# A change to a kernel

A Trainium2 kernel in Tile. Each change is traced through the code before it is run; then its result is given, and at the end why.

## The inputs

The reference program's inputs, by name, type and shape:

~~~text
x: float32 [4, 512, 512]
ctx_512: float32 [4, 512, 128]
g_xattn: float32 [2]
g_ffn: float32 [2]
L0_xattn_Wq: float32 [128, 128]
L0_xattn_Wk: float32 [128, 128]
L0_xattn_gamma_raw: float32 []
L0_ffn_router_w: float32 [512, 8]
L0_ffn_w_gate: float32 [8, 512, 256]
L0_ffn_w_up: float32 [8, 512, 256]
L0_ffn_w_down: float32 [8, 256, 512]
L0_ffn_sw_gate: float32 [512, 512]
L0_ffn_sw_up: float32 [512, 512]
L0_ffn_sw_down: float32 [512, 512]
L1_xattn_W_k: float32 [128, 128]
L1_xattn_b_k: float32 [128]
L1_xattn_ln_gamma: float32 [512]
L1_xattn_ln_beta: float32 [512]
L1_ffn_ln1_w: float32 [512]
L1_ffn_ln2_w: float32 [512]
L1_ffn_Wq: float32 [512, 512]
L1_ffn_Wk: float32 [512, 512]
L1_ffn_Wv: float32 [512, 512]
L1_ffn_Wo: float32 [512, 512]
L1_ffn_A: float32 [512, 16]
L1_ffn_B: float32 [16, 2048]
L1_ffn_W_in_base: float32 [2048, 512]
L1_ffn_W_up_base: float32 [2048, 512]
L1_ffn_W_down: float32 [512, 2048]
~~~

## The kernel

This version passes the check below. Parts that the changes do not touch are left out, as marked.

~~~python
from contextlib import ExitStack
import concourse.bass as bass
import concourse.tile as tile
from concourse import mybir
from concourse.masks import make_identity
from concourse._compat import with_exitstack
F32 = mybir.dt.float32
FR = mybir.dt.float32r
BF16 = mybir.dt.bfloat16
I32 = mybir.dt.int32
AF = mybir.ActivationFunctionType
ALU = mybir.AluOpType
AX = mybir.AxisListType
PSUM = bass.MemoryType.PSUM
DRAM = bass.MemoryType.DRAM
DVE = mybir.EngineType.DVE
FMAX = 3.4028234663852886e38
BIG = 3.0e38
BELOW = -(2.0**118)
NB = 4
S = 512
D = 512
C = 128
TT = S // 128
DC = D // 128
NT = NB * TT
E = 8
HE = 256
CAP = 576
LATE = 4
SOON = 256
FAR = 1.0e6
TOPK = int(512 * 0.3)
FF = 2048
NCH = FF // 128
G = 2
R = 16
NH = 16
HD = 32
SIM0 = 1.0 / (32.0**0.5 * 4.0)
SIM1 = 512.0**-0.5
QSCALE = 1.0 / HD**0.5
MID = TOPK - 4.5
GAINS = (1.0, 0.7, 0.45, 0.35)
SH_NOW = (4, 2, 2, 2)
SPLITS = (0, 0, 0, 8)
SPLITS_B = 2
EARLY = 5
PX = PN = PR = 0
ZN_V = True
XWP = (2, 1, 1, 1)
LOW_P = 0
PUTS = (2, 2, 2, 2)
WARM = 9
HOLD = ('weights', 'keys', 'stats', 'mask', 'search')
PW = 0
HLO = ()
VPV = False
YA = False
NP = (0, 0, 0, 0)
PRE = True
HSG = ()
PLAN = [
# ... lines 64 to 111 left out
def flamingo_kernel(ctx: ExitStack, tc: tile.TileContext, t: dict, out: bass.AP):
    nc = tc.nc
    def pool(stack, name, space=None, side=None):
        kw = {"space": space} if space is not None else {}
        return stack.enter_context(tc.tile_pool(name=name, bufs=1, side=side, reuse_waits="tile", **kw))
    const = pool(ctx, "const")
    small = pool(ctx, "small")
    dram = pool(ctx, "dram", DRAM)
    ppool = pool(ctx, "ppool")
    def page(k, name, dt=F32):
        return ppool.tile([128, DC, S], dt, tag=f"P{k}", name=name)
    def f32(ap):
        return ap.bitcast(F32)
    def split(raw, hi, lo, eng, eng2=None):
        if eng is nc.gpsimd:
            eng.tensor_scalar(hi, raw, 1.0, 0.0, ALU.mult, ALU.add)
        elif eng is nc.scalar:
            eng.copy(hi, raw)
        else:
            eng.tensor_copy(hi, raw)
        return (eng2 or eng).tensor_tensor(lo, raw, f32(hi), ALU.subtract)
    def mm3(ps, lhs, rhs, n, start=True, stop=True):
        i, last = 0, 3 * n - 1
        for k in range(n):
            (lh, ll), (rh, rl) = lhs(k), rhs(k)
            for a, b in ((lh, rh), (lh, rl), (ll, rh)):
                nc.tensor.matmul(ps, lhsT=a, rhs=b, start=start and i == 0, stop=stop and i == last)
                i += 1
    wq0 = const.tile([128, 2, C], F32, name="wq0")
    nc.sync.dma_start(wq0[:, 0], t["l0_wqT"])
    nc.scalar.dma_start(wq0[:, 1], t["l0_wkT"])
    sc = const.tile([128, 5], F32, name="sc")
# ... lines 144 to 146 left out
    ln1w = const.tile([128, DC], F32, name="ln1w")
    ln2w = const.tile([128, DC], F32, name="ln2w")
# ... lines 149 to 152 left out
    ident = const.tile([128, 128], F32, name="ident")
    make_identity(nc, ident)
    ones_b = const.tile([128, 128], BF16, name="ones_b")
    nc.gpsimd.memset(ones_b, 1.0)
    tri_b = const.tile([128, 128], BF16, name="tri_b")
# ... lines 158 to 160 left out
        pattern=[[1, 128]], channel_multiplier=-1,
    )
    iota8 = const.tile([128, 8], F32, name="iota8")
    for j in range(8):
        nc.gpsimd.memset(iota8[:, j : j + 1], float(j))
    mhalf = const.tile([128, 2 * TT], F32, name="mhalf")
    nc.gpsimd.memset(mhalf, -0.5)
    th = const.tile([128, 4], F32, name="th")
    nc.scalar.activation(th, sc[:, 0:4], AF.Tanh)
    gm = const.tile([128, 1], F32, name="gm")
# ... lines 171 to 173 left out
    ca = const.tile([128, 1], F32, name="ca")
    nc.vector.tensor_scalar(ca, gm, -1.0, 1.0, ALU.mult, ALU.add)
    nc.vector.tensor_tensor(ca, ca, g_x0, ALU.mult)
    gh, ghm = (const.tile([128, 1], F32, name=n) for n in ("gh", "ghm"))
    nc.vector.tensor_scalar(gh, g_f0, 0.5, None, ALU.mult)
    nc.vector.tensor_scalar(ghm, g_f0, -0.5, None, ALU.mult)
    cb = const.tile([128, 1], F32, name="cb")
    nc.vector.scalar_tensor_tensor(cb, gm, 0.25, g_x0, ALU.mult, ALU.mult)
    def row_stats(b, name):
        mv = small.tile([128, TT, 2], F32, tag="mv", bufs=2, name=f"mv_{name}")
        for i in range(TT):
            st = small.tile([128, 6], F32, tag="st", bufs=4, name=f"st_{name}_{i}")
            nc.vector.bn_stats(st, x[b][:, i, :])
            nc.vector.bn_aggr(mv[:, i, :], st)
        return mv
    def rsqrt(v, name, steps=3):
        n = v.shape[1]
        r = small.tile([128, n], F32, tag=f"rs{n}", bufs=4, name=f"rs_{name}")
        u = small.tile([128, n], F32, tag=f"rq_u{n}", bufs=2, name=f"rq_u_{name}")
        half = small.tile([128, n], I32, tag=f"rq_h{n}", bufs=2, name=f"rq_h_{name}")
        nc.vector.tensor_scalar(half, v.bitcast(I32), 1, None, ALU.logical_shift_right)
        nc.vector.tensor_scalar(r.bitcast(I32), half, -1.0, 1597463007.0, ALU.mult, ALU.add)
        for _ in range(steps):
            nc.vector.tensor_tensor(u, r, r, ALU.mult)
            nc.vector.scalar_tensor_tensor(u, u, -0.5, v, ALU.mult, ALU.mult)
            nc.vector.scalar_tensor_tensor(r, u, 1.5, r, ALU.add, ALU.mult)
        return r
    def rstd(mv, terms, name):
        n = len(terms)
        v = small.tile([128, 2 * TT], F32, tag="rp_v", bufs=2, name=f"rp_v_{name}")[:, 0 : n * TT]
        for k, (a, b) in enumerate(terms):
            nc.gpsimd.tensor_scalar(v[:, k * TT : (k + 1) * TT], mv[:, :, 1], a, b, ALU.mult, ALU.add)
        r = small.tile([128, 2 * TT], F32, tag="rp_r", bufs=2, name=f"rp_r_{name}")[:, 0 : n * TT]
        nc.gpsimd.tensor_tensor(r, v, mhalf[:, 0 : n * TT], ALU.pow)
        return r
    def minus_mean(mv, r, name):
        o = small.tile([128, TT], F32, tag="off", bufs=4, name=f"off_{name}")
        nc.gpsimd.tensor_tensor(o, mv[:, :, 0], r, ALU.mult)
        nc.gpsimd.tensor_scalar(o, o, -1.0, 0.0, ALU.mult, ALU.add)
        return o
    zg = dram.tile([E * CAP, D], F32, name="zg")
    yg = dram.tile([E * CAP, D], F32, name="yg")
    zd = dram.tile([NB * S, D], F32, name="zd")
    fb = dram.tile([NB * S, D], F32, name="fb")
    wqk = dram.tile([2, 2, 128, DC, D], F32, name="wqk")
    awd = dram.tile([2, 128, DC, 272], F32, name="awd")
    qk_d = dram.tile([NB, 4, 2, 2, 128, S], F32, name="qk_d")
    mT_d = dram.tile([NB, 64, S], F32, name="mT_d")
    wff = dram.tile([NCH, 128, 2, 3, 512], F32, name="wff")
    b_d = dram.tile([64, FF], F32, name="b_d")
    kv_d = dram.tile([NB, 128, 2, S], F32, name="kv_d")
    hr_d = dram.tile([NB, 2, 128, DC, S], F32, name="hr_d")
    xr_d = dram.tile([NB, 128, TT, D], F32, name="xr_d")
    rows_g = const.tile([128, NB, TT, 2], I32, name="rows_g")
    w2 = const.tile([128, NB, TT, 2], F32, name="w2")
    beyond_w = const.tile([128, NB, TT, E], F32, name="beyond_w")
    seen = const.tile([128, E], BF16, name="seen")
    nc.gpsimd.memset(seen, 0.0)
    past = const.tile([128, 1], F32, name="past")
    nc.gpsimd.memset(past, 0.0)
    def load_ff(n, k, raw):
        if k < 2:
            nc.sync.dma_start(raw, t[("W_inT", "W_upT")[k]][:, :, n * 128 : (n + 1) * 128])
            for c in range(DC):
                nc.scalar.mul(raw[:, c], raw[:, c], ln2w[:, c : c + 1])
        else:
            nc.sync.dma_start(raw.rearrange("p c n -> p (c n)"), t["W_dnT"][:, n])
        return raw.rearrange("p c n -> p (c n)")
    def split_ff(n, k, pl, stage, tag, bufs):
        raw = load_ff(n, k, stage(f"wff_{n}_{k}", [128, DC, 128]))
        hl = pl.tile([128, 2, 512], FR, tag=tag, bufs=bufs, name=f"wffs_{n}_{k}")
        split(raw, hl[:, 0], hl[:, 1], nc.gpsimd)
        nc.sync.dma_start(wff[n, :, :, k], f32(hl))
    later = [(split_ff, n, k) for n in range(EARLY) for k in range(3)]
    def halve(n, pl, stage, tag="whl", bufs=2):
        for f, *args in later[:n]:
            f(*args, pl, stage, tag, bufs)
        del later[:n]
    sw_ = ExitStack()
    if True:
        pw = pool(sw_, "pw")
        def wpage(name, shape, dt=FR):
            return pw.tile(shape, dt, tag="W", bufs=12, name=name)
        def stage(name, shape):
            return pw.tile(shape, F32, tag="wr", bufs=3, name=name)
# ... lines 259 to 261 left out
        def ps_tile(name, tag="ps"):
            return psa.tile([128, 512], F32, tag=tag, bufs=2, name=name)
        far = pa.tile([128, S], BF16, tag="junka", name="far")
        nc.vector.memset(far, 0.0)
        bad32 = pa.tile([128, 32], F32, name="bad32")
        nc.vector.memset(bad32, 0.0)
        ctx_of, of_batch, so_of, mark = {}, {}, {}, {}
        def load_ctx0(b):
            ctx_of[b] = pa.tile([128, S], F32, tag="ctxT", bufs=2, name=f"ctxT_{b}")
            nc.sync.dma_start(ctx_of[b], t["ctxT"][b])
        load_ctx0(0)
        load_ctx0(1)
        warm = psa.tile([128, 512], F32, tag="gu", bufs=2, name="warm")
        for _ in range(WARM):
# ... lines 276 to 278 left out
        wk1T = pa.tile([128, C], F32, name="wk1T")
        nc.sync.dma_start(wk1T, t["l1_wkT"])
        bk_col = pa.tile([128, 1], F32, name="bk_col")
        nc.sync.dma_start(bk_col, t["b_k"].rearrange("(d o) -> d o", o=1))
        bk_row = pa.tile([128, C], F32, name="bk_row")
        nc.sync.dma_start(bk_row, t["b_k"].partition_broadcast(128))
        rw = pa.tile([128, DC, E], F32, name="rw")
        nc.sync.dma_start(rw, t["router_w"])
        rw2 = [pa.tile([128, DC, 72], FR, name=f"rw2_{h}") for h in range(2)]
# ... lines 288 to 292 left out
        def prepare_weights():
            wo = [wpage(f"wo_{c}", [128, 2, D], F32) for c in range(2)]
            wv = [wpage(f"wv_{c}", [128, 2, D], F32) for c in range(2)]
            a_raw = pa.tile([128, DC, R], F32, name="a_raw")
# ... lines 297 to 301 left out
            bd = pa.tile([128, 4, 4, R], F32, name="bd")
            nc.gpsimd.memset(bd, 0.0)
            a2 = pa.tile([128, DC, R], F32, name="a2")
            nc.gpsimd.tensor_tensor(a2, a_raw, ln2w.unsqueeze(2).to_broadcast([128, DC, R]), ALU.mult)
            ps = psa.tile([128, 512], F32, tag="gu", bufs=2, name="woa")
# ... lines 307 to 316 left out
            for c in range(DC):
                ps = psa.tile([128, 512], F32, tag="gu", bufs=2, name=f"wva_{c}")
# ... lines 319 to 323 left out
                af = pa.tile([128, S], F32, tag="sg", bufs=2, name=f"af_{c}")
                nc.scalar.mul(af[:, 0:256], ps[:, 0:256], ln1w[:, c : c + 1])
                nc.gpsimd.tensor_scalar(af[:, 256:272], a2[:, c, :], 1.0, 0.0, ALU.mult, ALU.add)
                ah = pa.tile([128, 2, D], FR, tag="h", bufs=4, name=f"ah_{c}")[:, :, 0:272]
# ... lines 328 to 330 left out
            b_raw = pa.tile([128, FF // 8], F32, name="b_raw")
            nc.sync.dma_start(b_raw, t["B"].rearrange("r (q n) -> (r q) n", q=8))
            b_hl = pa.tile([128, 2, S], FR, tag="h", bufs=4, name="b_hl")[:, :, 0 : FF // 8]
# ... lines 334 to 353 left out
        def search(bs, nv, bn=False):
            T = len(bs) * TT
            key = "_".join(map(str, bs))
            def sm(tag, dt=F32, shape=(), bufs=1):
                return small.tile([128, 2 * TT, *shape], dt, tag=tag, bufs=bufs, name=f"{tag}_{key}")[:, 0:T]
# ... lines 359 to 362 left out
            for n, b in enumerate(bs):
                qk = []
                cT = ctx_of[b]
                for w in range(2):
                    ps = ps_tile(f"x0qk_{b}_{w}", "sr")
                    nc.tensor.matmul(ps, lhsT=wq0[:, w], rhs=cT, start=True, stop=True)
                    sb = pa.tile([128, S], F32, tag=f"x0{w}T", name=f"x0{w}T_{b}")
                    nc.scalar.copy(sb, ps)
                    qk.append(sb)
                raw = pa.tile([128, TT, S], F32, tag="raw", bufs=2, name=f"raw_{b}")
                raws.append(raw)
                for i in range(TT):
# ... lines 375 to 379 left out
                    if bn:
                        nc.scalar.copy(raw[:, i, :], ps)
                        st = small.tile([128, 6], F32, tag="st", bufs=4, name=f"st_s_{b}_{i}")
                        nc.vector.bn_stats(st, ps)
                        nc.vector.bn_aggr(mv[:, k, :], st)
                    else:
                        nc.scalar.activation(raw[:, i, :], ps, AF.Identity, accum_out=s1[:, k : k + 1])
                        junk = pa.tile([128, S], BF16, tag="junka", name=f"jq_{b}_{i}")
# ... lines 388 to 402 left out
            def score(k):
                return raws[k // TT][:, k % TT, :]
            for n, gain in enumerate(GAINS):
                for k in range(T):
                    if k < nv:
                        junk = pa.tile([128, S], BF16, tag="junkv", bufs=2, name=f"jv_{key}_{n}_{k}")
# ... lines 409 to 412 left out
                    else:
                        junk = pa.tile([128, S], BF16, tag="junka", name=f"ja_{key}_{n}_{k}")
# ... lines 415 to 430 left out
            for k in range(T):
                sign = pa.tile([128, S], BF16, tag="junkv", bufs=2, name=f"sign_{key}_{k}")
# ... lines 433 to 435 left out
                low = pa.tile([128, S], F32, tag="low", bufs=2, name=f"low_{key}_{k}")
# ... lines 437 to 448 left out
            badT = small.tile([32, 128], F32, tag="s_bT", name=f"s_bT_{key}")
            for p in range(0, 128, 32):
                nc.vector.transpose(badT[:, p : p + 32], bad32[p : p + 32])
            flag_i = small.tile([32, 1], I32, tag="s_fi", name=f"s_fi_{key}")
# ... lines 453 to 465 left out
        def search_all(score, thr, T, flag_i, key):
# ... lines 467 to 470 left out
            with tc.If(go > 0):
                m8 = small.tile([128, 8], F32, tag="f_m8", name=f"f_m8_{key}")
                low = pa.tile([128, S], F32, tag="low", bufs=2, name=f"f_low_{key}")
# ... lines 474 to 484 left out
        def stats0(bs, act=False):
            n = len(bs) * TT
            key = "_".join(map(str, bs))
            def sm(tag, shape=()):
                return small.tile([128, 2 * TT, *shape], F32, tag=tag, bufs=2, name=f"{tag}_{key}")[:, 0:n]
            mv = sm("mv0", (2,))
            v = sm("v0")
            if act:
                s1, s2, nm = sm("s0_1"), sm("s0_2"), sm("s0_n")
                for k in range(n):
                    junk = pa.tile([128, S], BF16, tag="junka", name=f"jx_{key}_{k}")
                    nc.scalar.activation(junk, x[bs[k // TT]][:, k % TT, :], AF.Identity, accum_out=s1[:, k : k + 1])
                nc.vector.tensor_scalar(nm, s1, -1.0 / D, None, ALU.mult)
                for k in range(n):
                    junk = pa.tile([128, S], BF16, tag="junka", name=f"jy_{key}_{k}")
# ... lines 500 to 503 left out
            else:
                for k in range(n):
                    st = small.tile([128, 6], F32, tag="st", bufs=4, name=f"st_x0_{key}_{k}")
# ... lines 507 to 510 left out
            so = small.tile([128, 2, 2 * TT], F32, tag="so", bufs=3, name=f"so_{key}")[:, :, 0:n]
# ... lines 512 to 519 left out
        def scale0(b):
            so = so_of.pop(b)
            for i in range(TT):
                nc.gpsimd.tensor_scalar(
                    x[b][:, i, :], x[b][:, i, :], so[:, 0, i : i + 1], so[:, 1, i : i + 1], ALU.mult, ALU.add
                )
        def masked(b):
            raw, thr = of_batch.pop(b)
            work = pa.tile([128, TT, S], F32, tag="work", bufs=2, name=f"work_{b}")
            for i in range(TT):
                nc.scalar.activation(work[:, i, :], raw[:, i, :], AF.Tanh, scale=SIM0 / 2)
                nc.gpsimd.tensor_scalar(work[:, i, :], work[:, i, :], cb, cb, ALU.mult, ALU.add)
                nc.vector.scalar_tensor_tensor(
                    work[:, i, :], raw[:, i, :], thr[:, i : i + 1], work[:, i, :], ALU.is_ge, ALU.mult
                )
            return work
        def xattn0(b, work):
            for i in range(TT):
                (nc.vector if i >= XWP[b] else nc.gpsimd).tensor_tensor(x[b][:, i, :], x[b][:, i, :], work[:, i, :], ALU.add)
                pt = ps_tile(f"at_{b}_{i}")
                for j in range(TT):
                    nc.tensor.transpose(
                        pt[:, j * 128 : (j + 1) * 128], work[:, j, i * 128 : (i + 1) * 128], ident
                    )
                nc.vector.tensor_tensor(x[b][:, i, :], pt, x[b][:, i, :], ALU.add)
        def normalised(b, work):
# ... lines 546 to 548 left out
            else:
                v = small.tile([128, TT], F32, tag="rq_v", bufs=2, name=f"rq_v_f0_{b}")
# ... lines 551 to 554 left out
            else:
                zT = (page(6, f"zTh_{b}", FR), pa.tile([128, DC, S], FR, tag="zTl", name=f"zTl_{b}"))
# ... lines 557 to 573 left out
        def router(b, zT, zn):
# ... lines 575 to 581 left out
            def sm(shape, tag, dt=F32, bufs=1):
                return pa.tile(shape, dt, tag=tag, bufs=bufs, name=f"{tag}_{b}")
            lgT = pa.tile([128, S], F32, tag="low", bufs=2, name=f"r_lgT_{b}")
# ... lines 585 to 647 left out
            for i in range(TT):
                for k in range(2):
                    waiting.append((zn[i], rows_s[:, i, k : k + 1]))
        def put(n):
            for src, at in waiting[:n]:
                p = nc.gpsimd.indirect_dma_start(
                    out=zg[:], out_offset=bass.IndirectOffsetOnAxis(ap=at, axis=0),
                    in_=src, in_offset=None, bounds_check=E * CAP - 1, oob_is_err=False,
                ).ins
                if puts:
                    tc.declare_no_dep(p, group="puts", reason="no two tokens share a row")
                tc.add_to_no_dep_group("puts", p)
                puts.append(p)
            del waiting[:n]
        def keys(b):
            cT = ctx_of.pop(b)
            ps = psa.tile([128, 512], F32, tag="acc", bufs=2, name=f"kvT_{b}")
            nc.tensor.matmul(ps, lhsT=wk1T, rhs=cT, start=True, stop=True)
            both = pa.tile([128, 2, S], F32, tag="h", bufs=4, name=f"kvs_{b}")
            nc.scalar.activation(both[:, 0], ps, AF.Identity, bias=bk_col)
            ps = psa.tile([128, 512], F32, tag="acc", bufs=2, name=f"kv_{b}")
# ... lines 669 to 678 left out
        def shared(b, zT):
            hs = []
            for n in range(4):
                cols = slice(n * 128, (n + 1) * 128)
                ps2 = []
                for w in ("sw_gate", "sw_up"):
                    ps = psa.tile([128, 512], F32, tag="gu", bufs=2, name=f"{w}_{b}_{n}")
# ... lines 686 to 690 left out
                sg = pa.tile([128, S], F32, tag="sg", bufs=2, name=f"sg0_{b}_{n}")
                nc.scalar.activation(sg, ps2[0], AF.Silu)
                nc.vector.tensor_tensor(sg, sg, ps2[1], ALU.mult)
                h = pa.tile([128, 2, S], FR, tag="h", bufs=4, name=f"h0_{b}_{n}")
# ... lines 695 to 700 left out
            for i in range(TT):
                tok = slice(i * 128, (i + 1) * 128)
                acc = psa.tile([128, 512], F32, tag="acc", bufs=2, name=f"acc0_{b}_{i}")
# ... lines 704 to 706 left out
        work, zT, zn, units = {}, {}, {}, {}
        def do(step):
            what, b, *n = step
            if what in HOLD and 0 in mark:
                with ExitStack() as held:
                    if what in HSG and "sg" in mark:
                        held.enter_context(tc.issue_after(mark["sg"]))
                    if what == "stats" and "zT" in mark:
                        held.enter_context(tc.issue_after(mark["zT"]))
                    for ins in mark[0].values():
                        held.enter_context(tc.issue_after(ins))
                    return do_(step)
            return do_(step)
# ... lines 720 to 757 left out
        for step in PLAN:
            if step[0] == "if":
                search_all(*st)
            else:
                st = do(step) or st
        put(len(waiting))
        sa.close()
        def expert_weights(e, eng, eng2):
            w = {}
            for n in ("w_gate", "w_up", "w_down"):
                raw = stage(f"{n}_{e}", [128, 1024])
                nc.sync.dma_start(raw, t[n][:, e].rearrange("p c n -> p (c n)"))
                hi, lo = wpage(f"{n}h_{e}", [128, 1024]), wpage(f"{n}l_{e}", [128, 1024])
                split(raw, hi, lo, eng, eng2)
                w[n] = (hi, lo)
            return w
        MORE = max(SOON, CAP - SOON)
        def expert_rows(e, r0, r1):
            rows = r1 - r0
            zT = pb.tile([128, 2, DC, MORE], FR, tag="zT", bufs=2, name=f"zgT_{e}_{r0}")
            for i in range(0, rows, 128):
                n = min(128, rows - i)
                z = pb.tile([128, D], F32, tag="z", bufs=3, name=f"zr_{e}_{r0}_{i}")
# ... lines 781 to 788 left out
        def expert(e, w, r0, r1, zT):
            rows = r1 - r0
            hs = []
            for j in range(2):
                h = pb.tile([128, 2, MORE], FR, tag="h", bufs=4, name=f"he_{e}_{r0}_{j}")
# ... lines 794 to 796 left out
                    def cut(c):
                        o = c * HE + j * 128
                        return w[n][0][:, o : o + 128], w[n][1][:, o : o + 128]
                    mm3(ps[:, :rows], cut, lambda c: (zT[:, 0, c, :rows], zT[:, 1, c, :rows]), DC)
                    ps2.append(ps)
                sg = pb.tile([128, MORE], F32, tag="sg", bufs=2, name=f"sge_{e}_{r0}_{j}")[:, :rows]
# ... lines 803 to 806 left out
            for i in range(0, rows, 128):
# ... lines 808 to 814 left out
                y = pb.tile([128, D], F32, tag="y", bufs=3, name=f"y_{e}_{r0}_{i}")
# ... lines 816 to 821 left out
        def beyond():
            past_b = small.tile([128, 1], BF16, name="past_b")
# ... lines 824 to 826 left out
            past_i = small.tile([128, 1], I32, name="past_i")
# ... lines 828 to 832 left out
            with tc.If(go > 0):
                with tc.For_i(0, NT) as it:
                    z = pb.tile([128, D], F32, tag="z", bufs=3, name="fz")
# ... lines 836 to 839 left out
                    zT = pb.tile([128, 512], F32, tag="z", bufs=3, name="fzT")
                    nc.vector.tensor_copy(zT, pt)
                    wv = small.tile([128, E], F32, name="fwv")
                    nc.vector.tensor_copy(wv, w_flat[:, bass.ds(it * E, E)])
                    sumy = pb.tile([128, D], F32, tag="y", bufs=3, name="fsum")
                    nc.vector.memset(sumy, 0.0)
                    for e in range(E):
# ... lines 847 to 850 left out
                        hs = pb.tile([128, MORE], F32, tag="sg", bufs=2, name=f"fh_{e}")
# ... lines 852 to 872 left out
                for b in range(NB):
                    for i in range(TT):
                        y = pb.tile([128, D], F32, tag="z", bufs=3, name=f"fa_{b}_{i}")
# ... lines 876 to 879 left out
        sp = ExitStack()
        psb = pool(sp, "psb", PSUM)
        shares = {"pt": 2, "gu": 4, "acc": 2}
        def bank_e(name, tag):
            return psb.tile([128, 512], F32, tag=tag, bufs=shares[tag], name=name)
# ... lines 885 to 889 left out
        last = list(reversed(range(E - LATE, E)))
# ... lines 891 to 913 left out
    def bank(name, tag="big", bufs=2):
        return ps1.tile([128, 512], F32, tag=tag, bufs=bufs, name=name)
    def way(b, name):
        return bank_e(name, "way") if b == 0 else bank(name, "way", 1)
    lng = px.tile([128, S], F32, name="lng")
    nc.sync.dma_start(lng, t["ln_gamma"].partition_broadcast(128))
    lnb = px.tile([128, S], F32, name="lnb")
    nc.sync.dma_start(lnb, t["ln_beta"].partition_broadcast(128))
    def combine(b):
        early = [page(k, f"yr_0_{k}") for k in (6, 5)] if b == 0 else None
        for i in range(TT):
            for k in range(2):
                if b == 0:
                    y = early[i // 2][:, (2 * i + k) % 4]
                else:
                    y = px.tile([128, D], F32, tag="zn", bufs=3, name=f"yr_{b}_{i}_{k}")
# ... lines 930 to 937 left out
    def xattn1(b):
        kvs = px.tile([128, 2, S], F32, tag="kv", name=f"kvr_{b}")
# ... lines 940 to 945 left out
        mv2 = small.tile([128, TT, 2], F32, tag="mv2", name=f"mv2_{b}")
        sims = []
        take = TT if b < 2 else 1
        for i in range(TT):
            z = px.tile([128, D], F32, tag="zn", bufs=3, name=f"x1n_{b}_{i}")
# ... lines 951 to 957 left out
            if at == 0:
                pT = page((4, 6)[b], f"pT_{b}") if take > 1 else px.tile([128, DC, 128], F32, tag="pT", name=f"pT_{b}_{i}")
# ... lines 960 to 967 left out
            oT = px.tile([128, S], F32, tag="oT", name=f"oTs_{b}_{i}")[:, 0 : take * 128]
            nc.scalar.copy(oT, ps[:, 0 : take * 128])
            for q in range(take):
# ... lines 971 to 973 left out
                sn = px.tile([128, S], F32, tag="sn", bufs=4, name=f"sn_{b}_{k}")
                nc.scalar.copy(sn, sp)
                sims.append(sn)
                st = small.tile([128, 6], F32, tag="st", bufs=4, name=f"st2_{b}_{k}")
# ... lines 978 to 982 left out
        nm = small.tile([128, TT], F32, tag="nm1", name=f"nm1_{b}")
        se = small.tile([128, TT], F32, tag="se1", name=f"se1_{b}")
        for i in range(TT):
# ... lines 986 to 998 left out
            cf = small.tile([128, 1], F32, tag="cf", bufs=2, name=f"cf_{b}_{i}")
# ... lines 1000 to 1006 left out
    def prepare(b):
# ... lines 1008 to 1013 left out
        for i in range(TT):
            z = px.tile([128, D], F32, tag="zn", bufs=3, name=f"f1n_{b}_{i}")
# ... lines 1016 to 1025 left out
            else:
                hi, lo = (
                    px.tile([128, DC, 128], FR, tag=f"hrt{h}", bufs=1, name=f"hrt{h}_{b}_{i}") for h in range(2)
# ... lines 1029 to 1035 left out
        gs = small.tile([128, TT], F32, tag="gs", name=f"gs_{b}")
# ... lines 1037 to 1043 left out
        nc.sync.dma_start(xr_d[b], x[b])
    def first(b):
        combine(b)
        yield
        yield from xattn1(b)
        yield from prepare(b)
    for _ in first(0):
# ... lines 1051 to 1061 left out
    s1 = ExitStack()
    p1 = pool(s1, "p1")
    ps1 = pool(s1, "ps1", PSUM)
    mask = p1.tile([128, S], F32, name="mask")
    nc.gpsimd.memset(mask, 0.0)
    nc.gpsimd.affine_select(
        out=mask[:, S - 128 :], in_=mask[:, S - 128 :], compare_op=ALU.is_ge, fill=-BIG, base=0,
        pattern=[[-1, 128]], channel_multiplier=1,
    )
    VS = 416
    vp = p1.tile([128, 3 * VS + 512], FR, name="vp")
    (nc.vector if VPV else nc.gpsimd).memset(f32(vp), 0.0)
    va = {}
    sums = {}
    def value(b):
        va[b] = p1.tile([128, TT, 272], F32, tag="va", bufs=2, name=f"va_{b}")
        aw = []
        for h in range(2):
            aw.append(p1.tile([128, DC, 272], FR, tag="wqk", bufs=2, name=f"aw_{b}_{h}"))
            nc.sync.dma_start(f32(aw[h]), awd[h])
        for i in range(TT):
            tok = slice(i * 128, (i + 1) * 128)
            ps = bank(f"va_{b}_{i}")
            mm3(
                ps[:, :272], lambda c: (hr[b][0][:, c, tok], hr[b][1][:, c, tok]),
                lambda c: (aw[0][:, c, :], aw[1][:, c, :]), DC,
            )
            nc.scalar.copy(va[b][:, i, :], ps[:, :272])
    def project(b, g):
        cols = slice(g * 128, (g + 1) * 128)
        dst = qk_d[b, g]
        for k in range(2):
            w = p1.tile([128, DC, 272], FR, tag="wqk", bufs=2, name=f"wqk_{b}_{g}_{k}")
            w = w.rearrange("p c n -> p (c n)")[:, : 2 * D].rearrange("p (h c n) -> p h c n", h=2, c=DC)
            if b == 0:
                raw = whole[:, (2 * g + k) % 4].rearrange("p (c n) -> p c n", c=DC)
                nc.sync.dma_start(raw, t[("WqT", "WkT")[k]][:, :, cols])
                for c in range(DC):
                    nc.gpsimd.tensor_scalar(
                        raw[:, c], raw[:, c], ln1w[:, c : c + 1], QSCALE if k == 0 else 1.0, ALU.mult, ALU.mult
                    )
                split(raw, w[:, 0], w[:, 1], nc.gpsimd)
                for h in range(2):
                    nc.sync.dma_start(wqk[k, h, :, :, cols], f32(w[:, h]))
            else:
                for h in range(2):
                    nc.sync.dma_start(f32(w[:, h]), wqk[k, h, :, :, cols])
            ps = bank(f"qk_{b}_{g}_{k}")
            mm3(
                ps, lambda c: (w[:, 0, c, :], w[:, 1, c, :]),
                lambda c: (hr[b][0][:, c, :], hr[b][1][:, c, :]), DC,
            )
            hl = p1.tile([128, 2, S], FR, tag="hl", bufs=2, name=f"hl_{b}_{g}_{k}")
            nc.scalar.copy(hl[:, 0], ps)
            nc.vector.tensor_tensor(hl[:, 1], ps, f32(hl[:, 0]), ALU.subtract)
            nc.sync.dma_start(dst[k].rearrange("h p s -> p h s"), f32(hl))
        stacks = {}
        for half in range(2):
            for k in range(2):
                stk = p1.tile([128, 2, S], FR, tag="stk", bufs=5, name=f"stk_{b}_{g}_{half}_{k}")
                order = (0, 0, 1, 1) if k == 0 else (0, 1, 0, 1)
                for j in range(4):
                    nc.sync.dma_start(
                        f32(stk[32 * j : 32 * j + 32]),
                        dst[k, order[j], half * 64 : half * 64 + 64].rearrange("(h d) s -> d h s", d=HD),
                    )
                stacks[half, k] = stk
        return stacks
    def heads(b, g, stacks):
        for i in range(TT):
            pad = vp[:, i * VS : i * VS + 512].rearrange("p (h w) -> p h w", w=128)
            v = va[b][:, i, g * 64 : (g + 1) * 64].rearrange("p (h r) -> p h r", r=R)
            nc.gpsimd.tensor_scalar(pad[:, :, 0:R], v, 1.0, 0.0, ALU.mult, ALU.add)
            nc.gpsimd.tensor_tensor(pad[:, :, R : 2 * R], v, f32(pad[:, :, 0:R]), ALU.subtract)
        se = small.tile([128, TT, 4], F32, tag="se", bufs=2, name=f"se_{b}_{g}")
        nm = small.tile([128, TT, 4], F32, tag="nm", bufs=2, name=f"nm_{b}_{g}")
        ob = bank(f"ob_{b}_{g}", "ob", 1)
        def scores(h):
            qs, ks = stacks[h // 2, 0][:, h % 2], stacks[h // 2, 1][:, h % 2]
            prob = []
            for q in range(TT):
                n_k = (q + 1) * 128
                sp = bank(f"s_{b}_{g}_{h}_{q}", "sc", 2)
                nc.tensor.matmul(
                    sp[:, :n_k], lhsT=qs[:, q * 128 : (q + 1) * 128], rhs=ks[:, :n_k], start=True, stop=True
                )
                p = p1.tile([128, n_k], F32, tag=f"p{q}", bufs=2, name=f"p_{b}_{g}_{h}_{q}")
                nc.vector.tensor_tensor_reduce(
                    p, sp[:, :n_k], mask[:, S - n_k :], -1.0, BIG, ALU.add, ALU.min, nm[:, q, h : h + 1]
                )
                nc.scalar.activation(
                    p, p, AF.Exp, bias=nm[:, q, h : h + 1], scale=-1.0, accum_out=se[:, q, h : h + 1]
                )
                prob.append(p)
            return prob
        def values(h, prob):
            for ksel in ((0,), (2,), (1, 3)):
                tp = bank(f"tp_{b}_{g}_{h}_{ksel[0]}", "tp", 2)
                o, at = 0, {}
                for k in ksel:
                    at[k] = o
                    for q in range(k, TT):
                        nc.tensor.transpose(tp[:, o : o + 128], prob[q][:, k * 128 : (k + 1) * 128], ident)
                        o += 128
                hl = p1.tile([128, 2, S], FR, tag="pT", bufs=2, name=f"pT_{b}_{g}_{h}_{ksel[0]}")
                nc.scalar.copy(hl[:, 0, :o], tp[:, :o])
                nc.vector.tensor_tensor(hl[:, 1, :o], tp[:, :o], f32(hl[:, 0, :o]), ALU.subtract)
                for k in ksel:
                    n_q = S - k * 128
                    for a in range(2):
                        nc.tensor.matmul(
                            ob[:, k * 128 :], lhsT=vp[:, k * VS + h * 96 : k * VS + h * 96 + 128],
                            rhs=hl[:, a, at[k] : at[k] + n_q],
                            start=(h == 0 and k == 0 and a == 0), stop=(h == 3 and k == 3 and a == 1),
                        )
        for h in range(4):
            values(h, scores(h))
            yield
        os = p1.tile([128, S], F32, tag="p3", bufs=2, name=f"os_{b}_{g}")
        nc.scalar.copy(os, ob)
        tp = bank(f"ot_{b}_{g}", "tp", 2)
        for q in range(TT):
            nc.tensor.transpose(tp[:, q * 128 : (q + 1) * 128], os[:, q * 128 : (q + 1) * 128], ident)
        ri = small.tile([128, TT, 4], F32, tag="ri", name=f"ri_{b}_{g}")
        nc.vector.reciprocal(ri, se)
        on = p1.tile([128, TT * 4, 32], F32, tag="p3", bufs=2, name=f"on_{b}_{g}")
        nc.vector.tensor_tensor(
            on, tp.rearrange("p (a w) -> p a w", w=32),
            ri.rearrange("p q h -> p (q h)").unsqueeze(2).to_broadcast([128, TT * 4, 32]), ALU.mult,
        )
        if g == 0:
            sums[b] = small.tile([128, TT, R], F32, tag="sums", bufs=2, name=f"sums_{b}")
            dst = sums[b]
        else:
            dst = small.tile([128, TT, R], F32, tag="part", name=f"part_{b}_{g}")
        nc.vector.tensor_reduce(dst, on.rearrange("p (q h) (a r) -> p q r (h a)", q=TT, r=R), AX.X, ALU.add)
        if g > 0:
            nc.vector.tensor_tensor(sums[b], sums[b], dst, ALU.add)
    def modulation(b):
        md = small.tile([128, TT, R], F32, tag="md", name=f"md_{b}")
        nc.scalar.activation(md, sums[b], AF.Tanh)
        nc.vector.scalar_tensor_tensor(md, md, 0.1, va[b][:, :, 256:272], ALU.mult, ALU.mult)
        m4 = p1.tile([128, TT, 4, R], FR, tag="p1", bufs=2, name=f"m4_{b}")
        for j in range(2):
            nc.vector.tensor_copy(m4[:, :, j, :], md)
            nc.vector.tensor_tensor(m4[:, :, 2 + j, :], md, f32(m4[:, :, 0, :]), ALU.subtract)
        tp = bank(f"mt_{b}", "tp", 2)
        for q in range(TT):
            nc.tensor.transpose(
                tp[:64, q * 128 : (q + 1) * 128], f32(m4[:, q].rearrange("p j r -> p (j r)")), ident
            )
        mT = p1.tile([64, S], F32, tag="p3", bufs=2, name=f"mTs_{b}")
        nc.vector.tensor_copy(mT, tp[:64, :])
        nc.sync.dma_start(mT_d[b], mT)
    units = [(b, g) for b in range(NB) for g in range(4)]
    ahead = {}
    def attention(b):
        for g in range(4):
            n = b * 4 + g
            if g == 3 and b + 1 < NB:
                value(b + 1)
            if n + 1 < len(units):
                ahead[n + 1] = project(*units[n + 1])
            yield from heads(b, g, ahead.pop(n))
        modulation(b)
    out_r = out.rearrange("b (t p) d -> b p t d", p=128)
    def ffn(b, xf, pl, banks, rings):
        gu_bank, acc_bank = banks
        mT = pl.tile([64, S], FR, tag="mTf", name=f"mT_{b}")
        nc.sync.dma_start(f32(mT), mT_d[b])
        nc.sync.dma_start(xf, xr_d[b])
        hs = []
        for at, n in enumerate([*range(EARLY, NCH), *range(EARLY)] if b == 0 else range(NCH)):
            j = at % G
            w = pl.tile([128, 2, 2, 512], FR, tag="wgu", bufs=rings[0], name=f"wgu_{b}_{n}")
            wd = pl.tile([128, 2, 512], FR, tag="wdn", bufs=rings[1], name=f"wdn_{b}_{n}")
            if b == 0 and n >= EARLY:
                for k, hl in enumerate((w[:, :, 0], w[:, :, 1], wd)):
                    raw = load_ff(n, k, whole[:, (n * 3 + k) % 4].rearrange("p (c n) -> p c n", c=DC))
                    split(raw, hl[:, 0], hl[:, 1], nc.gpsimd)
                    nc.sync.dma_start(wff[n, :, :, k], f32(hl))
            else:
                nc.sync.dma_start(f32(w), wff[n, :, :, 0:2])
                nc.sync.dma_start(f32(wd), wff[n, :, :, 2])
            bs = pl.tile([64, 128], FR, tag="bst", bufs=2, name=f"bst_{b}_{n}")
            nc.sync.dma_start(f32(bs), b_d[:, n * 128 : (n + 1) * 128])
            pss = []
            for k in range(2):
                ps = gu_bank(f"gu_{b}_{n}_{k}")
                mm3(
                    ps, lambda c: (w[:, 0, k, c * 128 : (c + 1) * 128], w[:, 1, k, c * 128 : (c + 1) * 128]),
                    lambda c: (hr[b][0][:, c, :], hr[b][1][:, c, :]), DC, stop=(k == 1),
                )
                if k == 0:
                    nc.tensor.matmul(ps, lhsT=bs, rhs=mT, start=False, stop=True)
                pss.append(ps)
            sg = pl.tile([128, S], F32, tag="sg", bufs=1, name=f"sg1_{b}_{n}")
            nc.scalar.activation(sg, pss[0], AF.Silu)
            nc.vector.tensor_tensor(sg, sg, pss[1], ALU.mult)
            h = pl.tile([128, 2, S], FR, tag="h", bufs=rings[2], name=f"h1_{b}_{n}")
            split(sg, h[:, 0], h[:, 1], nc.scalar, nc.gpsimd)
            hs.append((h, wd))
            if j == G - 1:
                for i in range(TT):
                    tok = slice(i * 128, (i + 1) * 128)
                    acc = acc_bank(f"acc1_{b}_{n}_{i}")
                    mm3(
                        acc, lambda m: (hs[m][0][:, 0, tok], hs[m][0][:, 1, tok]),
                        lambda m: (hs[m][1][:, 0], hs[m][1][:, 1]), G,
                    )
                    nc.vector.scalar_tensor_tensor(xf[:, i, :], acc, g_f1, xf[:, i, :], ALU.mult, ALU.add)
                    if at == NCH - 1:
                        nc.sync.dma_start(out_r[b, :, i, :], xf[:, i, :])
                hs = []
            yield
    nc.sync.dma_start(xr_d[3], x[3])
    whole = page(3, "whole")
    value(0)
    ahead[0] = project(0, 0)
    rest = first(1)
    for _ in attention(0):
        next(rest, None)
    for _ in rest:
# ... lines 1285 to 1296 left out
        for _ in attention(b):
# ... lines 1298 to 1302 left out
        for _ in ff:
# ... lines 1304 to 1309 left out
    p3 = pool(s3, "p3", side="right")
    ps3 = pool(s3, "ps3", PSUM)
    for _ in ffn(
        3, page(0, "xf_3"), p3,
        (lambda n: ps3.tile([128, 512], F32, tag="gu", bufs=5, name=n),
         lambda n: ps3.tile([128, 512], F32, tag="acc", bufs=3, name=n)), (4, 5, 4),
# ... lines 1316 to 1321 left out
    def rows(w):
        return w.reshape(w.shape[0] // 128, 128, -1).transpose(1, 0, 2)
    def experts(w):
        return w.reshape(w.shape[0], w.shape[1] // 128, 128, -1).transpose(2, 0, 1, 3)
# ... lines 1326 to 1357 left out
def kernel(**inputs):
# ... lines 1359 to 1363 left out
    for name, a in _laid_out(inputs).items():
        arrays[f"in_{name}"] = a
        t[name] = nc.dram_tensor(f"in_{name}", a.shape, mybir.dt.from_np(a.dtype), kind="ExternalInput").ap()
    out = nc.dram_tensor("out_0", (NB, S, D), mybir.dt.from_np(np.dtype("float32")), kind="ExternalOutput").ap()
# ... lines 1368 to 1372 left out
~~~

## The check

Each version is built for the chip and then run in the instruction-level simulator with its race detector on. The run must end, and the outputs must be finite and agree with the reference within bounds. A version can fail by a data race, a semaphore race, a deadlock, NaN or inf, wrong values, a read of memory that it has not written, or a refusal by the build. The simulator fills memory that was never written with NaN and refuses most reads of bytes that still belong to an earlier tile. Tile gives a tile its slot at its first write; tiles of one tag take their slots in the order in which the code first writes them, while other ready work may be reordered; a deadlock over slots is found when the kernel is built.

## Change 1, to the kernel above

~~~diff
--- before.py
+++ after.py
@@ -57,6 +57,8 @@
 HLO = ()
 VPV = False
 YA = False
+STK = 5
+PB = 2
 NP = (0, 0, 0, 0)
 PRE = True
 HSG = ()
@@ -222,6 +224,7 @@
     wff = dram.tile([NCH, 128, 2, 3, 512], F32, name="wff")
     b_d = dram.tile([64, FF], F32, name="b_d")
     kv_d = dram.tile([NB, 128, 2, S], F32, name="kv_d")
+    one_d = dram.tile([2, 2 * S], F32, name="one_d")
     hr_d = dram.tile([NB, 2, 128, DC, S], F32, name="hr_d")
     xr_d = dram.tile([NB, 128, TT, D], F32, name="xr_d")
     rows_g = const.tile([128, NB, TT, 2], I32, name="rows_g")
@@ -1062,15 +1065,22 @@
     s1 = ExitStack()
     p1 = pool(s1, "p1")
     ps1 = pool(s1, "ps1", PSUM)
-    mask = p1.tile([128, S], F32, name="mask")
+    mask = p1.tile([128, S], BF16, name="mask")
     nc.gpsimd.memset(mask, 0.0)
     nc.gpsimd.affine_select(
         out=mask[:, S - 128 :], in_=mask[:, S - 128 :], compare_op=ALU.is_ge, fill=-BIG, base=0,
         pattern=[[-1, 128]], channel_multiplier=1,
     )
-    VS = 416
-    vp = p1.tile([128, 3 * VS + 512], FR, name="vp")
-    (nc.vector if VPV else nc.gpsimd).memset(f32(vp), 0.0)
+    VW = 2 * R + 1
+    vp = p1.tile([128, TT, 2, 3 * VW], FR, name="vp")
+    nc.gpsimd.memset(f32(vp), 0.0)
+    for h in range(2):
+        o = h * 2 * VW + 2 * R
+        nc.gpsimd.memset(f32(vp[:, :, :, o : o + 1]), 1.0)
+    one_s = p1.tile([2, 2 * S], F32, tag="os", bufs=2, name="one_s")
+    nc.gpsimd.memset(one_s, 1.0)
+    nc.sync.dma_start(one_d, one_s)
+    MR, HI = nc.scalar.copy, nc.scalar.copy
     va = {}
     sums = {}
     def value(b):
@@ -1118,90 +1128,114 @@
         stacks = {}
         for half in range(2):
             for k in range(2):
-                stk = p1.tile([128, 2, S], FR, tag="stk", bufs=5, name=f"stk_{b}_{g}_{half}_{k}")
-                order = (0, 0, 1, 1) if k == 0 else (0, 1, 0, 1)
-                for j in range(4):
+                stk = p1.tile([128, 2, S], FR, tag="stk", bufs=STK, name=f"stk_{b}_{g}_{half}_{k}")
+                order = (0, 0, 1) if k == 0 else (0, 1, 0)
+                for j in range(3):
                     nc.sync.dma_start(
                         f32(stk[32 * j : 32 * j + 32]),
                         dst[k, order[j], half * 64 : half * 64 + 64].rearrange("(h d) s -> d h s", d=HD),
                     )
+                if k == 1:
+                    nc.sync.dma_start(f32(stk[96:98]).rearrange("x h s -> x (h s)"), one_d)
                 stacks[half, k] = stk
         return stacks
-    def heads(b, g, stacks):
+    def maxima(b, g, half, stacks):
+        key = f"{b}_{g}_{half}"
+        qs, ks = stacks[half, 0], stacks[half, 1]
+        nm = small.tile([128, 2, TT], F32, tag="nm", bufs=2, name=f"nm_{key}")
+        for h in range(2):
+            for q in range(TT):
+                n_k = (q + 1) * 128
+                sp = bank(f"s_{key}_{h}_{q}", "sc", 2)
+                nc.tensor.matmul(
+                    sp[:, :n_k], lhsT=qs[0:96, h, q * 128 : (q + 1) * 128], rhs=ks[0:96, h, :n_k], start=True, stop=True
+                )
+                junk = p1.tile([128, S], BF16, tag="junk", bufs=1, name=f"js_{key}_{h}_{q}")
+                nc.vector.tensor_tensor_reduce(
+                    junk[:, :n_k], sp[:, :n_k], mask[:, S - n_k :], -1.0, BIG, ALU.add, ALU.min, nm[:, h, q : q + 1]
+                )
+        hm = small.tile([128, 2, 2 * TT], FR, tag="hm", bufs=2, name=f"hm_{key}")
+        flat = nm.rearrange("p h q -> p (h q)")
+        nc.vector.tensor_copy(hm[:, 0], flat)
+        nc.vector.tensor_tensor(hm[:, 1], flat, f32(hm[:, 0]), ALU.subtract)
+        tp = bank(f"mx_{key}", "tp", 2)
+        nc.tensor.transpose(tp[0 : 4 * TT, 0:128], f32(hm).rearrange("p x n -> p (x n)"), ident)
+        mr = small.tile([4 * TT, 128], F32, tag="mr", bufs=2, name=f"mr_{key}")
+        MR(mr, tp[0 : 4 * TT, 0:128])
+        nc.sync.dma_start(f32(qs[96:98]).rearrange("x h (q n) -> x h q n", q=TT), mr)
+    def weighted(b, g, half, stacks):
+        key = f"{b}_{g}_{half}"
+        qs, ks = stacks[half, 0], stacks[half, 1]
         for i in range(TT):
-            pad = vp[:, i * VS : i * VS + 512].rearrange("p (h w) -> p h w", w=128)
-            v = va[b][:, i, g * 64 : (g + 1) * 64].rearrange("p (h r) -> p h r", r=R)
+            v = va[b][:, i, g * 64 + half * 32 : g * 64 + half * 32 + 32].rearrange("p (h r) -> p h r", r=R)
+            pad = vp[:, i, half].rearrange("p (h w) -> p h w", w=VW)[:, 0:3:2]
             nc.gpsimd.tensor_scalar(pad[:, :, 0:R], v, 1.0, 0.0, ALU.mult, ALU.add)
             nc.gpsimd.tensor_tensor(pad[:, :, R : 2 * R], v, f32(pad[:, :, 0:R]), ALU.subtract)
-        se = small.tile([128, TT, 4], F32, tag="se", bufs=2, name=f"se_{b}_{g}")
-        nm = small.tile([128, TT, 4], F32, tag="nm", bufs=2, name=f"nm_{b}_{g}")
-        ob = bank(f"ob_{b}_{g}", "ob", 1)
-        def scores(h):
-            qs, ks = stacks[h // 2, 0][:, h % 2], stacks[h // 2, 1][:, h % 2]
-            prob = []
-            for q in range(TT):
-                n_k = (q + 1) * 128
-                sp = bank(f"s_{b}_{g}_{h}_{q}", "sc", 2)
+        ob = bank(f"ob_{key}", "ob", 1)[0 : 2 * VW]
+        def part(blocks, first, last):
+            h0, k0 = blocks[0]
+            sp = bank(f"t_{key}_{h0}_{k0}", "tp", 2)
+            o, at = 0, []
+            for h, k in blocks:
+                n_q = S - k * 128
                 nc.tensor.matmul(
-                    sp[:, :n_k], lhsT=qs[:, q * 128 : (q + 1) * 128], rhs=ks[:, :n_k], start=True, stop=True
-                )
-                p = p1.tile([128, n_k], F32, tag=f"p{q}", bufs=2, name=f"p_{b}_{g}_{h}_{q}")
-                nc.vector.tensor_tensor_reduce(
-                    p, sp[:, :n_k], mask[:, S - n_k :], -1.0, BIG, ALU.add, ALU.min, nm[:, q, h : h + 1]
-                )
-                nc.scalar.activation(
-                    p, p, AF.Exp, bias=nm[:, q, h : h + 1], scale=-1.0, accum_out=se[:, q, h : h + 1]
-                )
-                prob.append(p)
-            return prob
-        def values(h, prob):
-            for ksel in ((0,), (2,), (1, 3)):
-                tp = bank(f"tp_{b}_{g}_{h}_{ksel[0]}", "tp", 2)
-                o, at = 0, {}
-                for k in ksel:
-                    at[k] = o
-                    for q in range(k, TT):
-                        nc.tensor.transpose(tp[:, o : o + 128], prob[q][:, k * 128 : (k + 1) * 128], ident)
-                        o += 128
-                hl = p1.tile([128, 2, S], FR, tag="pT", bufs=2, name=f"pT_{b}_{g}_{h}_{ksel[0]}")
-                nc.scalar.copy(hl[:, 0, :o], tp[:, :o])
-                nc.vector.tensor_tensor(hl[:, 1, :o], tp[:, :o], f32(hl[:, 0, :o]), ALU.subtract)
-                for k in ksel:
-                    n_q = S - k * 128
-                    for a in range(2):
-                        nc.tensor.matmul(
-                            ob[:, k * 128 :], lhsT=vp[:, k * VS + h * 96 : k * VS + h * 96 + 128],
-                            rhs=hl[:, a, at[k] : at[k] + n_q],
-                            start=(h == 0 and k == 0 and a == 0), stop=(h == 3 and k == 3 and a == 1),
-                        )
-        for h in range(4):
-            values(h, scores(h))
-            yield
-        os = p1.tile([128, S], F32, tag="p3", bufs=2, name=f"os_{b}_{g}")
+                    sp[:, o : o + n_q], lhsT=ks[0:98, h, k * 128 : (k + 1) * 128], rhs=qs[0:98, h, k * 128 :],
+                    start=True, stop=True,
+                )
+                at.append(o)
+                o += n_q
+            p = p1.tile([128, S], F32, tag="p", bufs=PB, name=f"p_{key}_{h0}_{k0}")
+            nc.scalar.activation(p, sp, AF.Exp)
+            for a in at:
+                nc.gpsimd.affine_select(
+                    out=p[:, a : a + 128], in_=p[:, a : a + 128], compare_op=ALU.is_ge, fill=0.0, base=0,
+                    pattern=[[1, 128]], channel_multiplier=-1,
+                )
+            hl = p1.tile([128, 2, S], FR, tag="pT", bufs=2, name=f"pT_{key}_{h0}_{k0}")
+            HI(hl[:, 0], p)
+            nc.vector.tensor_tensor(hl[:, 1], p, f32(hl[:, 0]), ALU.subtract)
+            for (h, k), a in zip(blocks, at):
+                n_q = S - k * 128
+                for x in range(2):
+                    nc.tensor.matmul(
+                        ob[:, k * 128 :], lhsT=vp[:, k, half, h * VW : (h + 2) * VW],
+                        rhs=hl[:, x, a : a + n_q],
+                        start=first and (h, k) == blocks[0] and x == 0, stop=last and (h, k) == blocks[-1] and x == 1,
+                    )
+        part([(0, 0)], True, False)
+        part([(0, 1), (0, 3)], False, False)
+        yield
+        part([(1, 0)], False, False)
+        part([(1, 1), (1, 3)], False, False)
+        part([(0, 2), (1, 2)], False, True)
+        os = p1.tile([2 * VW, S], F32, tag="os", bufs=2, name=f"os_{key}")
         nc.scalar.copy(os, ob)
-        tp = bank(f"ot_{b}_{g}", "tp", 2)
+        tp = bank(f"ot_{key}", "tp", 2)
         for q in range(TT):
-            nc.tensor.transpose(tp[:, q * 128 : (q + 1) * 128], os[:, q * 128 : (q + 1) * 128], ident)
-        ri = small.tile([128, TT, 4], F32, tag="ri", name=f"ri_{b}_{g}")
-        nc.vector.reciprocal(ri, se)
-        on = p1.tile([128, TT * 4, 32], F32, tag="p3", bufs=2, name=f"on_{b}_{g}")
+            nc.tensor.transpose(
+                tp[:, q * 2 * VW : (q + 1) * 2 * VW], os[:, q * 128 : (q + 1) * 128], ident[0 : 2 * VW, 0 : 2 * VW]
+            )
+        tv = tp[:, 0 : TT * 2 * VW].rearrange("p (a w) -> p a w", w=VW)
+        ri = small.tile([128, TT * 2], F32, tag="ri", name=f"ri_{key}")
+        nc.vector.reciprocal(ri, tv[:, :, 2 * R])
+        on = p1.tile([128, TT * 2, 2 * R], F32, tag="on", name=f"on_{key}")
         nc.vector.tensor_tensor(
-            on, tp.rearrange("p (a w) -> p a w", w=32),
-            ri.rearrange("p q h -> p (q h)").unsqueeze(2).to_broadcast([128, TT * 4, 32]), ALU.mult,
+            on, tv[:, :, 0 : 2 * R], ri.unsqueeze(2).to_broadcast([128, TT * 2, 2 * R]), ALU.mult,
         )
-        if g == 0:
+        if g + half == 0:
             sums[b] = small.tile([128, TT, R], F32, tag="sums", bufs=2, name=f"sums_{b}")
             dst = sums[b]
         else:
-            dst = small.tile([128, TT, R], F32, tag="part", name=f"part_{b}_{g}")
+            dst = small.tile([128, TT, R], F32, tag="part", name=f"part_{key}")
         nc.vector.tensor_reduce(dst, on.rearrange("p (q h) (a r) -> p q r (h a)", q=TT, r=R), AX.X, ALU.add)
-        if g > 0:
+        if g + half > 0:
             nc.vector.tensor_tensor(sums[b], sums[b], dst, ALU.add)
+        yield
     def modulation(b):
         md = small.tile([128, TT, R], F32, tag="md", name=f"md_{b}")
         nc.scalar.activation(md, sums[b], AF.Tanh)
         nc.vector.scalar_tensor_tensor(md, md, 0.1, va[b][:, :, 256:272], ALU.mult, ALU.mult)
-        m4 = p1.tile([128, TT, 4, R], FR, tag="p1", bufs=2, name=f"m4_{b}")
+        m4 = p1.tile([128, TT, 4, R], FR, tag="on", name=f"m4_{b}")
         for j in range(2):
             nc.vector.tensor_copy(m4[:, :, j, :], md)
             nc.vector.tensor_tensor(m4[:, :, 2 + j, :], md, f32(m4[:, :, 0, :]), ALU.subtract)
@@ -1210,7 +1244,7 @@
             nc.tensor.transpose(
                 tp[:64, q * 128 : (q + 1) * 128], f32(m4[:, q].rearrange("p j r -> p (j r)")), ident
             )
-        mT = p1.tile([64, S], F32, tag="p3", bufs=2, name=f"mTs_{b}")
+        mT = p1.tile([64, S], F32, tag="os", bufs=2, name=f"mTs_{b}")
         nc.vector.tensor_copy(mT, tp[:64, :])
         nc.sync.dma_start(mT_d[b], mT)
     units = [(b, g) for b in range(NB) for g in range(4)]
@@ -1222,7 +1256,12 @@
                 value(b + 1)
             if n + 1 < len(units):
                 ahead[n + 1] = project(*units[n + 1])
-            yield from heads(b, g, ahead.pop(n))
+            stacks = ahead.pop(n)
+            maxima(b, g, 1, stacks)
+            yield from weighted(b, g, 0, stacks)
+            if n + 1 < len(units):
+                maxima(*units[n + 1], 0, ahead[n + 1])
+            yield from weighted(b, g, 1, stacks)
         modulation(b)
     out_r = out.rearrange("b (t p) d -> b p t d", p=128)
     def ffn(b, xf, pl, banks, rings):
@@ -1278,6 +1317,7 @@
     whole = page(3, "whole")
     value(0)
     ahead[0] = project(0, 0)
+    maxima(0, 0, 0, ahead[0])
     rest = first(1)
     for _ in attention(0):
         next(rest, None)
~~~

### Trace

**Step 1. Hunks in order.**
- Constants `STK = 5` and `PB = 2`.
- DRAM tile `one_d` [2, 1024].
- `mask` becomes BF16. `vp` becomes [128, 4, 2, 99] with ones columns. `one_s` [2, 1024] takes tag `os`. `MR` and `HI` are scalar copies.
- `project`: three row blocks per `stk` instead of four, plus ones in rows 96:98 of the k stacks.
- `heads` becomes `maxima` (tags `sc`, `junk`, `nm`, `hm`, `mr`, bank `tp`) and `weighted` (banks `ob`, `tp`; tags `p`, `pT`, `os`, `ri`, `on`, `sums`, `part`).
- `modulation`: `m4` to tag `on`, `mT` to tag `os`.
- `attention` interleaves maxima and weighted; one `maxima` call goes before `first(1)`.

**Step 2. Mask and maximum.** -3e38 fits in bf16, whose exponent range is that of fp32. The reduction forms -(score+mask) with min from 3e38, so `nm` is -max. For q=0, n_k=128 reads `mask[:, 384:512]`, the triangle; for q=3 all 512 columns. `junk` is bf16, but 3e38 stays finite there, and `nm` is F32. It has one PSUM and one SBUF input. Closed.

**Step 3. Stack rows.** Old orders gave hh, hl, lh, ll. New (0,0,1) with (0,1,0) gives hh, hl, lh in rows 0:96; only the tiny low-low product goes. `maxima` reads 0:96, all written by three DMAs. `weighted` reads 0:98. For k stacks, rows 96:98 come from `one_d`, written from `one_s` after a full memset, before the first `project`. For q stacks they come from the `mr` DMA. Rows 98:128 are unwritten, and no line reads them.

**Step 4. The row DMA.** `hm` flattens to 16 columns, x*8+h*4+q. The transpose gives `tp[0:16, 0:128]`, copied to `mr` [16,128]. The destination is `f32(qs[96:98])` as x h q n, [2,2,4,128]. Both hold 2048 elements in the same order, so the values land right: x=0 the high part, x=1 the remainder. Is the unequal shape (16×128 against 2×2×4×128) accepted? Partition is dim 0 on both sides, which satisfies the Trainium skill's page on DMA. It does not say whether a builder demands equal shapes, and no printed line settles it. This remains an open risk, not a finding.

**Step 5. Exponent.** Out rows are keys, columns are queries from k*128. The sum adds 1*(hi+lo) of -max. The select keeps j-p >= 0, so a query at or after the key; the rest become 0. Could masked entries overflow Exp first? They are scores above a causal maximum; inf needs a gap near 88, while Q is scaled by 1/sqrt(32). No evidence points to that. Parts: 512; 384+128; 512; 384+128; 256+256. Every `sp` column is written before Exp reads all 512. A second start in `sp` clears bits, not data, and nothing accumulates there.

**Step 6. Value layout.** VW=33. Head 0 is in 0:33, zeros in 33:66, head 1 in 66:99. The ones are at o=32 and o=98. `[:, 0:3:2]` picks slots 0 and 2 and writes only 0:32 of each, so ones and zeros persist. Head 0 uses columns 0:66, head 1 uses 33:99: [zeros, head 1]. Output rows are 0:33 and 33:66.

**Step 7. Accumulation in `ob`.** The first matmul, block (0,0), x=0, covers all 512 columns with start. The Trainium skill's PSUM page says the flag clears the bank on the quadrants written; M=66 stays the same for every later matmul. Each head gets k=0,1,3,2, both x, and stop falls on (1,2), x=1. The yield inside leaves the group open, but tag `ob` has its own bank. Closed.

**Step 8. Epilogue.** Four transposes of [66,128] fill 264 columns. As (8,33), index 32 is the softmax sum. Every query has its own key, so the sum is positive. `on` is [128,8,32]; the reduction over h and a gives [128,4,16]. `sums` starts at g+half=0; the other seven halves add to it. Correct.

**Step 9. PSUM banks.** Tags big 2, sc 2, tp 2, ob 1, way 1: 8 banks, as before. Engine use of each bank runs through tile dependencies.

**Step 10. Slots of `stk`.** Unit 0 takes slots 0-3. Unit 1 takes slot 4, then unit 0's h0k0, h0k1, h1k0. `maxima(1, half 0)` needs the first two, free after `weighted(0, half 0)`. `maxima(1, half 1)` comes after `weighted(0, half 1)`. A middle trip repeats this modulo 5.
Is there a ring on the sync queue? The h1k1 DMA of unit n+1 waits for unit n's h1k0, freed by `weighted(n,1)`, which needs the `mr` DMA of (n,1). That DMA is written later in the code on the same queue. In fixed program order this would be a cycle. The first writes of one tag are held in order, however; the `mr` DMA writes an already held tile and is ready, so it may go ahead. The tp order mx(n,1), t(n,0), mx(n+1,0), t(n,1) needs no later stack. No cycle is shown.

**Step 11. Other rings.** `mr` has 2 slots, released by its DMA. `os` holds `one_s`, then os tiles, then `mT`: each is finished before reuse. `on` has one slot; `m4` follows the last reduction. `vp` halves are rewritten only after the matmuls of the previous unit, by tracked dependencies.

**Step 12. Space.** In p1 the old p0..p3 took (1024 because of m4, 1024, 1536, 2048)*2 = 11264 B. New p 4096, os 8192, on 1024, junk 1024 = 14336. mask -1024, vp -3872: net -1824. `small` gains mr 1024 and hm 128, and loses se 128, nm 64, ri 32: about +928, in all phases. The earlier phases' total cannot be formed.

**Step 13. Yields and last trip.** `weighted` yields twice, so four per unit, as before. Unit 15 skips `project` and the next maxima; its half-0 maxima ran in unit 14. Unit 0's half 0 is covered by the added call.

**Step 14. Weighing.** No certain fault is found. The open risks are the unequal shapes of the `mr` DMA, the queue order of step 10 and 928 B in `small`. The riskiest new access is the `weighted` read of `qs[96:98]`, closed by `nc.sync.dma_start(f32(qs[96:98])..., mr)`, which every half receives before its read. A pass is forecast.

Verdict before the run: it passes the check (chance of passing: 71 in 100).

### Result

The version produced NaN or inf.

~~~text
NonfiniteError: dt.float32@t_0_0_0_0_0_6457_set:[[512, 128], [1, 512]]_acted has 436 nonfinite elements, 0.665283203125%
~~~

## Trying a fix

The name `t_0_0_0_0_0` is the score bank of `part([(0, 0)], True, False)` for batch 0, group 0, half 0; `acted` points to the `AF.Exp` applied to it. Of 128 × 512 = 65536 elements, 436 are nonfinite, 0.665%. Missing max rows would likely spoil whole columns of 128, and 436 is no multiple of that. The first 128 columns hold 128 × 127 / 2 = 8128 keys later than their query. The max row leaves them out, so score minus max may pass about 88.7 there, and Exp gives inf. The select zeroes them only afterwards. Step 5 asked this and dismissed it. The line at fault is `nc.scalar.activation(p, sp, AF.Exp)`. A bound before Exp is needed; one at 80 leaves allowed exponents, at most about 0, exact. All five parts share this line.

~~~diff
--- before.py
+++ after.py
@@ -1186,5 +1186,6 @@
                 o += n_q
             p = p1.tile([128, S], F32, tag="p", bufs=PB, name=f"p_{key}_{h0}_{k0}")
-            nc.scalar.activation(p, sp, AF.Exp)
+            nc.vector.tensor_scalar(p, sp, 80.0, None, ALU.min)
+            nc.scalar.activation(p, p, AF.Exp)
             for a in at:
                 nc.gpsimd.affine_select(
~~~

Exp of 80 is about 5.5e34, finite in fp32, and the existing select then replaces every masked entry by 0 before the split and the value matmuls. Allowed entries pass the minimum unchanged. The clamp has one PSUM input and writes the already allotted `p`, so no space is added; `sp` is released after it. The remaining risk is a wrong value or a race further on that the early stop hid, chiefly around the max-row DMA. Chance of passing: 77 in 100.

The patched version passed the check.

The run confirms that an upper bound before Exp removes the nonfinite values and that no second failure hid behind them; the patched version was not run on a chip. The patch cures the fault; for its own data it adds the order of the minimum after the score matmuls and Exp after the minimum. It gives up Exp's direct read of `sp` for a VectorE pass over all 512 columns. The code would also allow the cap on only the 128-column blocks listed in `at`.

## Why change 1 failed

The deciding rule is fp32 arithmetic on the order of the code: a maximum bounds only the elements it was taken over, and `nm` is taken after `mask` is added, while Exp reads the unmasked scores. A select placed after Exp cannot keep Exp's own results finite.

Before the change, `tensor_tensor_reduce` wrote the masked scores into `p` as well as their bound into `nm`, so `AF.Exp` read only masked values.

On a chip the select with `fill=0.0` should replace these values before `HI` or any matmul reads them, so likely only the checker objects. This is not run.

The trace in hindsight. Step 5 found the exact place and closed it wrongly: "inf needs a gap near 88, while Q is scaled by 1/sqrt(32)", then "No evidence points to that." A scale bounds nothing without a bound on the projections. Query 0 has one causal key, so its maximum is a single score that any of 127 later keys in the block may exceed. Printed lines prove the missing bound; the size of the gap depends on the inputs. Step 14 then left this risk off its list.

Step 12 miscounts. `p0` takes 512 B per slot and `p1` 1024 B, so the old tags total (512 + 1024 + 1536 + 2048) × 2 = 10240 B, not 11264, and `m4` shared tag `p1`. The net in `p1` is -800 B, not -1824. The +928 B in `small` recounts correctly. The open risks of steps 4 and 10 did not stop the patched version, which keeps those lines.

To carry over. When a softmax change moves the causal mask from before Exp to after it, check that the subtracted maximum, or a cap before Exp, still bounds every element Exp reads; a maximum over unmasked keys only does not bound the masked ones.
